# A change to a kernel

A Trainium2 kernel in Tile for eight cores. Each change is traced through the code before it is run; then its result is given, and at the end why.

## The inputs

From the reference program:

~~~python
kernel_name = 'mk_xattn_ffn_d2_seqx_r4_84fd2f'
~~~

The reference program's inputs, by name, type and shape, before any split over the cores:

~~~text
x: bfloat16 [8, 256, 256]
ctx_1024: bfloat16 [8, 256, 256]
L0_xattn_ifgate_w: bfloat16 [16, 768]
L0_xattn_ifgate_b: bfloat16 [16]
L0_xattn_outnorm_w: bfloat16 [256]
L0_ffn_w1: bfloat16 [1024, 256]
L0_ffn_b1: bfloat16 [1024]
L0_ffn_w2: bfloat16 [256, 1024]
L0_ffn_b2: bfloat16 [256]
L1_ffn_Wg: bfloat16 [256, 8]
L1_ffn_bg: bfloat16 [8]
L1_ffn_W1: bfloat16 [8, 256, 1024]
L1_ffn_b1: bfloat16 [8, 1024]
L1_ffn_W2: bfloat16 [8, 1024, 256]
L1_ffn_b2: bfloat16 [8, 256]
~~~

## The kernel

This version passes the check below. Parts that the changes do not touch are left out, as marked.

~~~python
import numpy as np
from contextlib import ExitStack
from concourse import bass, mybir
from concourse.masks import make_identity
F32 = mybir.dt.float32
BF = mybir.dt.bfloat16
H16 = mybir.dt.float16
ACT = mybir.ActivationFunctionType
OP = mybir.AluOpType
AX = mybir.AxisListType
MESH = ("core_a", "core_b", "hbm")
NEG = -30000.0
MAGIC = 1536.0
LOGF = float(np.log(np.float32(1.0 - 10 * 1e-8)))
SC = float(1.0 / np.sqrt(32.0))
LNEXP = "natural_log_exp_and_others"
def input_shard_spec():
    return {"x": (MESH, None, None), "ctx_1024": (MESH, None, None)}
def kernel(tc, ins, outs):
    nc = tc.nc
    V, S, T, G, Y = nc.vector, nc.scalar, nc.tensor, nc.gpsimd, nc.sync
    out = outs[0]
    with ExitStack() as es:
        cst = es.enter_context(tc.tile_pool(name="cst", bufs=1))
        wrk = es.enter_context(tc.tile_pool(name="wrk", bufs=1))
        rot = es.enter_context(tc.tile_pool(name="rot", bufs=2))
        psm = es.enter_context(tc.tile_pool(name="psm", bufs=5, space=bass.MemoryType.PSUM))
        psp = es.enter_context(tc.tile_pool(name="psp", bufs=2, space=bass.MemoryType.PSUM))
        psw = es.enter_context(tc.tile_pool(name="psw", bufs=1, space=bass.MemoryType.PSUM))
        pwarm = psw.tile([128, 512], F32, name="pwarm")
        def warm(n, w=512):
            for _ in range(n):
                T.matmul(pwarm[:, 0:w], lhsT=onesB[:], rhs=onesB[:, 0:1].to_broadcast([128, w]), start=True, stop=True)
        def bank(dt=F32, pool=None):
            n = 512 if dt == F32 else 1024
            return (pool or psm).tile([128, n], dt, tag="b", name="bk")
        def pbank(dt=F32):
            return bank(dt, psp)
        def after(inst):
            return tc.issue_after(getattr(inst, "ins", inst))
        acl = S.preload_act_table_set(LNEXP)
        x_in = cst.tile([128, 2, 256], BF, name="x_in")
        cx = cst.tile([128, 2, 258], BF, name="cx")
        ifw = cst.tile([128, 768], BF, name="ifw")
        V.memset(ifw[:].bitcast(F32), 0.0)
        ifb = cst.tile([1, 16], BF, name="ifb")
        w1n = cst.tile([128, 8, 256], BF, name="w1n")
        rows = cst.tile([1, 2, 256], BF, name="rows")
        w2n = cst.tile([128, 2, 1024], BF, name="w2n")
        b1r = cst.tile([128, 1024], BF, name="b1r")
        wg = cst.tile([128, 2, 8], BF, name="wg")
        bg = cst.tile([1, 8], BF, name="bg")
        mb1 = cst.tile([128, 8, 8], BF, name="mb1")
        mb2 = cst.tile([128, 256], BF, name="mb2")
        W1 = cst.tile([128, 8, 2, 1024], BF, name="W1")
        W2 = cst.tile([128, 8, 8, 256], BF, name="W2")
        Y.dma_start(out=x_in[:], in_=ins["x"][0].rearrange("(n p) d -> p n d", p=128))
        Y.dma_start(out=ifw[0:16, :], in_=ins["L0_xattn_ifgate_w"][:, :])
        Y.dma_start(out=cx[:, :, 0:256], in_=ins["ctx_1024"][0].rearrange("(n p) d -> p n d", p=128))
        Y.dma_start(out=ifb[:], in_=ins["L0_xattn_ifgate_b"].rearrange("(o f) -> o f", o=1))
        Y.dma_start(out=w1n[:], in_=ins["L0_ffn_w1"].rearrange("(n p) d -> p n d", p=128))
        Y.dma_start(out=rows[:, 0, :], in_=ins["L0_xattn_outnorm_w"].rearrange("(o f) -> o f", o=1))
        Y.dma_start(out=rows[:, 1, :], in_=ins["L0_ffn_b2"].rearrange("(o f) -> o f", o=1))
        Y.dma_start(out=w2n[:], in_=ins["L0_ffn_w2"].rearrange("(n p) d -> p n d", p=128))
        Y.dma_start(out=wg[:], in_=ins["L1_ffn_Wg"].rearrange("(n p) e -> p n e", p=128))
        Y.dma_start(out=bg[:], in_=ins["L1_ffn_bg"].rearrange("(o e) -> o e", o=1))
        with nc.allow_non_contiguous_dma(reason="small bias"):
            Y.dma_start(out=mb1[:], in_=ins["L1_ffn_b1"].rearrange("e (p j) -> p e j", j=8))
        ms = ExitStack()
        ms.enter_context(tc.manual_schedule(engines={mybir.EngineType.PE, mybir.EngineType.Activation, mybir.EngineType.DVE, mybir.EngineType.Pool}))
        onesf = cst.tile([128, 128], F32, name="onesf")
        V.memset(onesf[:], 1.0)
        onesb = cst.tile([1, 128], BF, name="onesb")
        V.memset(onesb[:], 1.0)
        idf = cst.tile([128, 128], F32, name="idf")
        G.affine_select(out=idf[:], in_=onesf[:], pattern=[[-1, 128]], base=0, channel_multiplier=1,
                        compare_op=OP.is_equal, fill=0.0)
        idb = cst.tile([128, 128], BF, name="idb")
        V.tensor_copy(idb[:], idf[:])
        utri = cst.tile([128, 128], H16, name="utri")
        G.affine_select(out=utri[:], in_=onesf[:], pattern=[[1, 128]], base=0, channel_multiplier=-1,
                        compare_op=OP.is_ge, fill=0.0)
        def cbias(v, name):
            t = cst.tile([128, 1], F32, name=name)
            V.memset(t[:], v)
            return t
# ... lines 87 to 90 left out
        KS = float(np.sqrt(32e-6))
        ebd = cbias(5e-5 / SC * KS, "ebd")
        ebm = cbias(float(-np.log(SC)), "ebm")
        idh = cst.tile([128, 128], H16, name="idh")
        V.tensor_copy(idh[:], idf[:])
        onesh = cst.tile([128, 128], H16, name="onesh")
        V.tensor_copy(onesh[:], onesf[:])
        onesB = cst.tile([128, 128], BF, name="onesB")
        V.tensor_copy(onesB[:], onesf[:])
        sel = cst.tile([128, 8], H16, name="sel")
        V.tensor_tensor(out=sel[:], in0=idh[:, 0:8], in1=idh[:, 64:72], op=OP.add)
        gspT = wrk.tile([128, 256], H16, name="gspT")
        G.memset(gspT[:].bitcast(F32), 0.0)
        G.memset(gspT[32:64, :], -1.0)
        R = cst.tile([128, 8, 256], H16, name="R")
        def rsel(q):
            S.copy(R[:, q * 2:q * 2 + 2, :], sel[:, q * 2:q * 2 + 2].unsqueeze(2).to_broadcast([128, 2, 256]))
        rsel(0)
        rsel(1)
        Gt = wrk.tile([128, 256], H16, name="Gt")
        G.memset(Gt[:].bitcast(F32), 0.0)
        kZ = cst.tile([128, 8, 256], BF, name="kZ")
        G.memset(kZ[:].rearrange("p a b -> p (a b)").bitcast(F32), 0.0)
        mk = cst.tile([128, 256], H16, name="mk")
        G.memset(mk[:].bitcast(F32), 0.0)
        G.affine_select(out=mk[:], in_=mk[:], pattern=[[1, 256]], base=0, channel_multiplier=-1,
                        compare_op=OP.is_ge, fill=NEG)
        nbig = cst.tile([8, 256], F32, name="nbig")
        G.memset(nbig[:], -3e38)
        va = cst.tile([128, 2, 8, 33], BF, name="va")
        G.memset(va[:, :, :, 32:33], 1.0)
        G.tensor_copy(va[:, :, :, 0:32], cx[:, :, 0:256].rearrange("p n (h d) -> p n h d", h=8))
        cT = cst.tile([128, 2, 256], BF, name="cT")
        cTf = cT[:].rearrange("p a b -> p (a b)")
        def kz(p, eng):
            eng.tensor_copy(kZ[p * 32:p * 32 + 32].rearrange("q (c h) s -> q c h s", c=2)[:, :, p, :], cT[p * 32:p * 32 + 32])
        iar = wrk.tile([128, 256], BF, name="iar")
        G.memset(iar[:].bitcast(F32), 0.0)
        G.memset(b1r[:].bitcast(F32), 0.0)
        G.memset(mb2[:].bitcast(F32), 0.0)
        G.memset(cx[:, :, 256:258], 1.0)
        gwb = wrk.tile([128, 2, 128], BF, name="gwb")
        G.memset(gwb[:].rearrange("p a b -> p (a b)").bitcast(F32), 0.0)
        dti = cst.tile([128, 256], F32, name="dti")
        G.iota(dti[:], pattern=[[1, 256]], base=0, channel_multiplier=-1, allow_small_or_imprecise_dtypes=True)
        for e in range(4):
            Y.dma_start(out=W1[:, e], in_=ins["L1_ffn_W1"][e].rearrange("(n p) f -> p n f", p=128))
            Y.dma_start(out=W2[:, e], in_=ins["L1_ffn_W2"][e].rearrange("(p j) d -> p j d", j=8))
        Y.dma_start(out=b1r[0:1, :], in_=ins["L0_ffn_b1"].rearrange("(o f) -> o f", o=1))
        Y.dma_start(out=b1r[64:65, :], in_=ins["L0_ffn_b1"].rearrange("(o f) -> o f", o=1))
        Y.dma_start(out=mb2[0:8, :], in_=ins["L1_ffn_b2"][:, :])
        for e in range(4, 8):
            Y.dma_start(out=W1[:, e], in_=ins["L1_ffn_W1"][e].rearrange("(n p) f -> p n f", p=128))
            Y.dma_start(out=W2[:, e], in_=ins["L1_ffn_W2"][e].rearrange("(p j) d -> p j d", j=8))
        def small(nm, n=1, dt=F32):
            return wrk.tile([128, n], dt, name=nm)
        class N:
            pass
        ter = cst.tile([128, 2, 2048], BF, name="ter")
        def ternary(wn, nm_, slot, idx, dsts):
# ... lines 151 to 153 left out
            o.be = cst.tile([128, 1], F32, name=nm_ + "be")
            o.ib = cst.tile([128, 1], F32, name=nm_ + "ib")
            cs = cst.tile([128, 1], F32, name=nm_ + "cs")
            def absv(eng=V):
                U16 = mybir.dt.uint16
                eng.tensor_scalar(out=o.ter.bitcast(U16), in0=fl.bitcast(U16), scalar1=0x7FFF, scalar2=None, op0=OP.bitwise_and)
            def colsum():
                o.pt = pbank()
                for q in range(16):
                    T.matmul(o.pt[:, 0:1], lhsT=o.ter[:, q * 128:(q + 1) * 128], rhs=onesB[:, 0:1], start=(q == 0), stop=(q == 15))
            def csum(eng):
                (S.copy if eng is S else V.tensor_copy)(cs[:], o.pt[:, 0:1])
            def total():
                T.matmul(o.pt[:, 1:2], lhsT=onesf[:], rhs=cs[:], start=True, stop=True)
            def beta():
                V.tensor_scalar(out=o.be[:], in0=o.pt[:, 1:2], scalar1=1.0 / 262144.0, scalar2=1e-5, op0=OP.mult, op1=OP.max)
                V.reciprocal(o.ib[:], o.be[:])
            def rnd(eng):
                eng.tensor_scalar(out=o.ter, in0=fl, scalar1=o.ib[:], scalar2=192.0, op0=OP.mult, op1=OP.add)
            def clip(eng):
                eng.tensor_scalar(out=o.ter, in0=o.ter, scalar1=193.0, scalar2=191.0, op0=OP.min, op1=OP.max)
            def tr(q):
                pt = pbank(BF)
                for j in range(8):
                    T.transpose(pt[:, j * 128:(j + 1) * 128], o.ter[:, idx(q, j)], idb[:])
                return pt
            def ev(q, h, pt, eng):
                d, src = dsts(q * 2 + h), pt[:, h * 512:(h + 1) * 512]
                if eng is S:
                    S.activation(out=d, in_=src, func=ACT.Copy, bias=-192.0)
                else:
                    V.tensor_scalar(out=d, in0=src, scalar1=-192.0, scalar2=None, op0=OP.add)
            o.csum, o.absv, o.colsum, o.total, o.beta, o.rnd, o.clip, o.tr, o.ev = csum, absv, colsum, total, beta, rnd, clip, tr, ev
            return o
        w1T = cst.tile([128, 2, 1024], BF, name="w1T")
        w2T = cst.tile([128, 8, 256], BF, name="w2T")
        gain = cst.tile([128, 256], F32, name="gain")
        b2b = cst.tile([128, 256], F32, name="b2b")
        def frows():
            pb = pbank()
            T.matmul(pb[:, :], lhsT=onesb[:], rhs=rows[:].rearrange("o a b -> o (a b)"), start=True, stop=True)
            S.activation(out=gain[:], in_=pb[:, 0:256], func=ACT.Identity, bias=one1[:])
            S.copy(b2b[:], pb[:, 256:512])
        def i1(k, f):
            return slice(f * 256 + k * 128, f * 256 + k * 128 + 128)
        def i2(q, j):
            ft, dh = q * 4 + j // 2, j % 2
            return slice(dh * 1024 + ft * 128, dh * 1024 + ft * 128 + 128)
        t1 = ternary(w1n, "w1", 0, i1, lambda q: w1T[:, q // 2, (q % 2) * 512:(q % 2) * 512 + 512])
        t2 = ternary(w2n, "w2", 1, i2, lambda q: w2T[:, q * 2:(q + 1) * 2, :].rearrange("p a b -> p (a b)"))
        kf = cst.tile([128, 2, 256], BF, name="kf")
        dec = cst.tile([128, 256], F32, name="dec")
        pk = cst.tile([128, 512], F32, name="pk")
        mvA = wrk.tile([128, 2, 2], F32, name="mvA")
        stA = wrk.tile([128, 2, 6], F32, name="stA")
        xn = wrk.tile([128, 2, 256], BF, name="xnA")
        for t in range(2):
            V.bn_stats(out=stA[:, t, :], in_=x_in[:, t, :])
        for t in range(2):
            V.bn_aggr(out=mvA[:, t, :], in_=stA[:, t, :])
        rsA = small("rsA", 2)
        S.activation(out=rsA[:], in_=mvA[:, :, 1], func=ACT.Ln, bias=e5[:], scale=1.0)
        S.activation(out=rsA[:], in_=rsA[:], func=ACT.Exp, scale=-0.5)
        warm(2)
        pw = pbank(BF)
        for k in range(6):
            T.transpose(pw[:, k * 128:(k + 1) * 128], ifw[:, k * 128:(k + 1) * 128], idb[:])
        ifT = cst.tile([128, 6, 16], BF, name="ifT")
        S.copy(ifT[:], pw[:, 0:768].rearrange("p (k g) -> p k g", k=6)[:, :, 0:16])
        pc = bank(BF)
        for c in range(2):
            for s in range(2):
                T.transpose(pc[:, c * 256 + s * 128: c * 256 + s * 128 + 128], cx[:, s, c * 128:(c + 1) * 128], idb[:])
        for t in range(2):
            V.tensor_scalar(out=xn[:, t, :], in0=x_in[:, t, :], scalar1=mvA[:, t, 0:1], scalar2=rsA[:, t:t + 1], op0=OP.subtract, op1=OP.mult)
        S.copy(cTf, pc[:, 0:512])
        rsel(2)
        rsel(3)
        kz(1, G)
        kz(3, G)
        warm(2, 256)
        pq = bank(BF)
        for t in range(2):
            for c in range(2):
                T.transpose(pq[:, c * 256 + t * 128:c * 256 + t * 128 + 128], xn[:, t, c * 128:(c + 1) * 128], idb[:])
        qT = wrk.tile([128, 2, 256], BF, name="qT")
        V.tensor_copy(qT[:].rearrange("p a b -> p (a b)"), pq[:, 0:512])
        kz(0, V)
        kz(2, V)
        G.tensor_scalar(out=pk[:], in0=cTf, scalar1=0.0, scalar2=None, op0=OP.max)
        warm(2, 256)
        pg = pbank()
        for t in range(2):
            sl = slice(t * 128, (t + 1) * 128)
            o = pg[:, t * 16:t * 16 + 16]
            T.matmul(o, lhsT=onesb[:], rhs=ifb[:], start=True, stop=False)
            for i, (k, c) in enumerate([(2, 0), (4, 0), (3, 1), (5, 1)]):
                T.matmul(o, lhsT=cT[:, c, sl], rhs=ifT[:, k, :], start=False, stop=False)
            for c in range(2):
                T.matmul(o, lhsT=qT[:, c, sl], rhs=ifT[:, c, :], start=False, stop=(c == 1))
        r = wrk.tile([128, 2, 16], F32, name="r")
        S.activation(out=r[:].rearrange("p a b -> p (a b)"), in_=pg[:, 0:32], func=ACT.Exp, scale=2.0 / 15.0)
        groups = [([0, 1], 0), ([2, 3], 0), ([4, 5], 0), ([6, 7], 0), ([0, 1, 2, 3], 1), ([4, 5, 6, 7], 1)]
        scs = [wrk.tile([128, 512], BF, name=f"sc{gi}") for gi in range(6)]
        pscs = {}
        def score(gi):
            heads, s = groups[gi]
            w = 256 if s == 0 else 128
            psc = bank()
            psv = psc[:].rearrange("p (h w) -> p h w", w=w)
            for i, h in enumerate(heads):
                T.matmul(psv[:, i, :], lhsT=kZ[:, h, s * 128:(s + 1) * 128], rhs=qT[:, h // 4, 256 - w:256], start=True, stop=True)
            pscs[gi] = psc
        def sc_ev(gi, eng):
            (S.copy if eng is S else V.tensor_copy)(scs[gi][:], pscs[gi][:])
        V.tensor_scalar(out=r[:], in0=r[:], scalar1=1.0, scalar2=None, op0=OP.add)
        V.reciprocal(r[:], r[:])
        warm(1, 256)
        score(0)
        score(1)
        warm(2, 256)
        sc_ev(0, S)
        ef = wrk.tile([128, 2, 8], F32, name="ef")
        S.activation(out=ef[:], in_=r[:, :, 8:16], func=ACT.Exp, scale=30.0, bias=mg15[:])
        L = wrk.tile([128, 2, 8], F32, name="L")
        S.activation(out=L[:], in_=ef[:], func=ACT.Ln, bias=one1[:], scale=1.0)
        ig = wrk.tile([128, 2, 8], F32, name="ig")
        V.tensor_scalar(out=ig[:], in0=r[:, :, 0:8], scalar1=-30.0, scalar2=15.0, op0=OP.mult, op1=OP.add)
        t1.absv()
        score(2)
        Lh = wrk.tile([128, 2, 2, 8], H16, name="Lh")
        V.tensor_copy(Lh[:, 0], L[:])
        V.tensor_tensor(out=Lh[:, 1], in0=L[:], in1=Lh[:, 0], op=OP.subtract)
        sc_ev(1, S)
        t1.colsum()
        warm(2, 256)
        pcs = pbank()
        for i in range(2):
            T.matmul(pcs[:, 0:8], lhsT=utri[:], rhs=Lh[:, i, 0, :], start=(i == 0), stop=(i == 1))
        for i in range(2):
            T.matmul(pcs[:, 8:16], lhsT=onesh[:], rhs=Lh[:, i, 0, :], start=(i == 0), stop=False)
        for i in range(2):
            T.matmul(pcs[:, 8:16], lhsT=utri[:], rhs=Lh[:, i, 1, :], start=False, stop=(i == 1))
        score(3)
        sc_ev(2, S)
        gs = wrk.tile([128, 2, 8], F32, name="gs")
        V.tensor_tensor(out=gs[:].rearrange("p a b -> p (a b)"), in0=ig[:].rearrange("p a b -> p (a b)"), in1=pcs[:, 0:16], op=OP.add)
        csb = wrk.tile([128, 2, 8], F32, name="csb")
        S.copy(csb[:].rearrange("p a b -> p (a b)"), pcs[:, 0:16])
        t2.absv()
        pgt = pbank()
        for t in range(2):
            T.transpose(pgt[0:8, t * 128:(t + 1) * 128], gs[:, t, :], idf[:])
        pgu = bank()
        for t in range(2):
            T.transpose(pgu[0:8, t * 128:(t + 1) * 128], gs[:, t, :], idf[:])
        score(4)
        S.copy(gspT[0:8, :], pgu[0:8, 0:256])
        V.tensor_tensor_scan(out=Gt[0:8, :], data0=pgt[0:8, 0:256], data1=nbig[:], initial=-3e38, op0=OP.max, op1=OP.max)
        sc_ev(3, S)
        sc_ev(4, S)
        V.tensor_tensor(out=gspT[64:72, :], in0=pgu[0:8, 0:256], in1=gspT[0:8, :], op=OP.subtract)
        score(5)
        t1.csum(S)
        sc_ev(5, S)
        def gd(h):
            V.tensor_scalar(out=R[32:40, h, :], in0=Gt[0:8, :], scalar1=idf[0:8, h:h + 1], scalar2=None, op0=OP.mult)
        for h in range(4):
            gd(h)
        sTs = []
        pas = {}
        def arg_mask(gi):
            heads, s = groups[gi]
            w = 256 if s == 0 else 128
            nh = len(heads)
            pa = bank()
            T.matmul(pa[:].rearrange("p (h w) -> p h w", w=w), lhsT=idh[:], rhs=mk[:, 0:w].unsqueeze(1).to_broadcast([128, nh, w]), start=True, stop=False)
            pas[gi] = pa
        def arg(gi):
            heads, s = groups[gi]
            w = 256 if s == 0 else 128
            T.matmul(pas[gi][:].rearrange("p (h w) -> p h w", w=w), lhsT=gspT[:, s * 128:(s + 1) * 128],
                     rhs=R[:, heads[0]:heads[-1] + 1, 256 - w:256], start=False, stop=True)
        for gi in range(4):
            arg_mask(gi)
        arg(0)
        t1.total()
        for gi, (heads, s) in enumerate(groups):
            w = 256 if s == 0 else 128
            if gi < 2:
                gd(gi * 2 + 4)
                gd(gi * 2 + 5)
            if gi == 0:
                t1.beta()
                t1.rnd(G)
            if gi == 3:
                t2.beta()
                t2.rnd(G)
            D = rot.tile([128, 512], BF, tag="D", name="D", bufs=3)
            S.activation(out=D[:], in_=pas[gi][:], func=ACT.Exp)
            if gi < 5:
                arg(gi + 1)
            if gi < 2:
                arg_mask(gi + 4)
            sT = wrk.tile([128, len(heads), w], BF, name=f"sT{gi}")
            V.tensor_tensor(out=sT[:].rearrange("p a b -> p (a b)"), in0=scs[gi][:], in1=D[:], op=OP.mult)
            sTs.append(sT)
            if gi == 0:
                t2.colsum()
                t2.csum(S)
            if gi == 1:
                t2.total()
        frows()
        pgn = pbank(H16)
        for t in range(2):
            T.transpose(pgn[:, t * 128:(t + 1) * 128], Gt[:, t * 128:(t + 1) * 128], idh[:])
        nm = wrk.tile([128, 2, 8], F32, name="nm")
        V.tensor_tensor(out=nm[:], in0=csb[:], in1=pgn[:, 0:256].rearrange("p (a b) -> p a b", a=2)[:, :, 0:8], op=OP.subtract)
        em = wrk.tile([128, 2, 8], F32, name="em")
        S.activation(out=em[:], in_=nm[:], func=ACT.Exp, bias=ebm[:], scale=1.0)
        t1.clip(V)
        t2.clip(V)
        x1 = wrk.tile([128, 2, 256], F32, name="x1")
        pvs = []
        for t in range(2):
            po = bank()
            pv = po[:, 0:264].rearrange("p (h d) -> p h d", d=33)
            for h in range(8):
                T.matmul(pv[:, h, :], lhsT=sTs[h // 2][:, h % 2, t * 128:(t + 1) * 128], rhs=va[:, 0, h, :], start=True, stop=(t == 0))
                if t == 1:
                    T.matmul(pv[:, h, :], lhsT=sTs[4 + h // 4][:, h % 4, :], rhs=va[:, 1, h, :], start=False, stop=True)
            pvs.append(pv)
        sq = wrk.tile([128, 2, 8, 32], F32, name="sqA")
        og = wrk.tile([128, 2, 8, 32], F32, name="ogA")
        d = wrk.tile([128, 2, 8], F32, name="dA")
        ss = wrk.tile([128, 2, 8], F32, name="ssA")
        wt = [t1.tr(0), t1.tr(1)]
        for t in range(2):
            pv = pvs[t]
            S.activation(out=sq[:, t], in_=pv[:, :, 0:32], func=ACT.Square)
            V.scalar_tensor_tensor(out=d[:, t], in0=pv[:, :, 32], scalar=-1.0, in1=em[:, t, :], op0=OP.mult, op1=OP.max)
        for t in range(2):
            V.tensor_tensor(out=d[:, t], in0=d[:, t], in1=pvs[t][:, :, 32], op=OP.max)
        S.activation(out=d[:], in_=d[:], func=ACT.Square, scale=KS, bias=ebd[:])
        t1.ev(0, 0, wt[0], S)
        for t in range(2):
            V.tensor_reduce(out=ss[:, t], in_=sq[:, t], axis=AX.X, op=OP.add)
        V.tensor_tensor(out=ss[:], in0=ss[:], in1=d[:], op=OP.add)
        S.activation(out=ss[:], in_=ss[:], func=ACT.Ln, scale=1.0 / 32.0)
        S.activation(out=ss[:], in_=ss[:], func=ACT.Exp, scale=-0.5)
        t1.ev(0, 1, wt[0], S)
        t1.ev(1, 0, wt[1], S)
        t1.ev(1, 1, wt[1], S)
        wt = [t2.tr(0), t2.tr(1)]
        warm(4)
        t2.ev(0, 0, wt[0], S)
        for t in range(2):
            V.tensor_tensor(out=og[:, t], in0=pvs[t][:, :, 0:32], in1=gain[:].rearrange("p (h d) -> p h d", d=32), op=OP.mult)
        for t in range(2):
            V.tensor_tensor(out=og[:, t], in0=og[:, t], in1=ss[:, t].unsqueeze(2).to_broadcast([128, 8, 32]), op=OP.mult)
            V.tensor_tensor(out=x1[:, t, :], in0=og[:, t].rearrange("p h d -> p (h d)"), in1=x_in[:, t, :], op=OP.add)
        def stats2(x, nm):
            st = wrk.tile([128, 2, 6], F32, name=nm + "st")
            mv = wrk.tile([128, 2, 2], F32, name=nm + "mv")
            for t in range(2):
                V.bn_stats(out=st[:, t, :], in_=x[:, t, :])
            for t in range(2):
                V.bn_aggr(out=mv[:, t, :], in_=st[:, t, :])
            return mv
        x1b = wrk.tile([128, 2, 256], F32, name="x1b")
        xc = wrk.tile([128, 2, 256], F32, name="xc")
        MB, cB, kB, ab, iab, icB, lnB = (wrk.tile([128, 2], F32, name=n) for n in ("MB", "cB", "kB", "abB", "iab", "icB", "lnB"))
        q1 = wrk.tile([128, 2, 256], H16, name="q1")
        q1T = wrk.tile([128, 2, 2, 128], BF, name="q1T")
        for t in range(2):
            G.tensor_tensor(out=x1b[:, t, :], in0=x1[:, t, :], in1=b2b[:], op=OP.add)
        mv = stats2(x1, "B")
        S.activation(out=lnB[:], in_=mv[:, :, 1], func=ACT.Ln, scale=1.0 + 1e-5, bias=e10[:])
        S.activation(out=icB[:], in_=lnB[:], func=ACT.Exp, scale=0.5)
        S.activation(out=cB[:], in_=lnB[:], func=ACT.Exp, scale=-0.5)
        S.activation(out=pk[:], in_=pk[:], func=ACT.Ln, bias=one1[:], scale=1.0)
        t2.ev(0, 1, wt[0], S)
        t2.ev(1, 0, wt[1], S)
        t2.ev(1, 1, wt[1], S)
        S.preload_act_table_set("gelu_and_others")
        warm(4)
        for t in range(2):
            V.tensor_scalar(out=xc[:, t, :], in0=x1[:, t, :], scalar1=mv[:, t, 0:1], scalar2=None, op0=OP.subtract)
        for t in range(2):
            V.tensor_reduce(out=MB[:, t:t + 1], in_=xc[:, t, :], axis=AX.X, op=OP.max, apply_absolute_value=True)
        V.tensor_scalar(out=MB[:], in0=MB[:], scalar1=1e-10, scalar2=1.0 / 127.0, op0=OP.max, op1=OP.mult)
        V.reciprocal(kB[:], MB[:])
        for t in range(2):
            V.tensor_scalar(out=q1[:, t, :], in0=xc[:, t, :], scalar1=kB[:, t:t + 1], scalar2=MAGIC, op0=OP.mult, op1=OP.add)
        V.scalar_tensor_tensor(out=iab[:], in0=kB[:], scalar=t1.ib[:], in1=icB[:], op0=OP.mult, op1=OP.mult)
        V.scalar_tensor_tensor(out=ab[:], in0=MB[:], scalar=t1.be[:], in1=cB[:], op0=OP.mult, op1=OP.mult)
        p1 = bank(H16)
        for t in range(2):
            for k in range(2):
                T.transpose(p1[:, t * 256 + k * 128:t * 256 + (k + 1) * 128], q1[:, t, k * 128:(k + 1) * 128], idh[:])
        pr = pbank()
        for t in range(2):
            T.transpose(pr[0:1, t * 128:(t + 1) * 128], iab[:, t:t + 1], idf[:])
        for t in range(2):
            V.tensor_scalar(out=q1T[:, t].rearrange("p a b -> p (a b)"), in0=p1[:, t * 256:(t + 1) * 256], scalar1=-MAGIC, scalar2=None, op0=OP.add)
        S.copy(iar[0:1, :], pr[0:1, 0:256])
        V.tensor_tensor(out=iar[64:65, :], in0=pr[0:1, 0:256], in1=iar[0:1, :], op=OP.subtract)
        V.scalar_tensor_tensor(out=pk[:], in0=cTf, scalar=0.0, in1=pk[:], op0=OP.min, op1=OP.add)
        hh = wrk.tile([128, 2, 1024], F32, name="hh")
        am = wrk.tile([128, 2, 2], F32, name="am")
        sqa = wrk.tile([128, 2, 2], F32, name="sqa")
        phs = []
        for t in range(2):
            for n in range(2):
                ph = bank()
                for k in range(2):
                    T.matmul(ph[:], lhsT=q1T[:, t, k, :], rhs=w1T[:, k, n * 512:(n + 1) * 512], start=(k == 0), stop=False)
                phs.append(ph)
            for n in range(2):
                T.matmul(phs[t * 2 + n][:], lhsT=iar[:, t * 128:(t + 1) * 128], rhs=b1r[:, n * 512:(n + 1) * 512], start=False, stop=True)
        warm(6)
        M2, s2, c2, k2_, ab2 = (wrk.tile([128, 2], F32, name=n) for n in ("M2", "s2", "c2", "k2", "ab2"))
        q2 = wrk.tile([128, 2, 1024], H16, name="q2")
        x2 = wrk.tile([128, 2, 256], F32, name="x2")
        q2T = wrk.tile([128, 2, 8, 128], BF, name="q2T")
        jkb = wrk.tile([128, 1024], BF, name="jkb")
        C2 = float(1e-5 * np.sqrt(1e-5))
        def amax(t, n):
            V.tensor_reduce(out=am[:, t, n:n + 1], in_=hh[:, t, n * 512:(n + 1) * 512], axis=AX.X, op=OP.max, apply_absolute_value=True)
        def mx(t, i):
            c1 = slice(t, t + 1)
            if i == 0:
                V.tensor_tensor(out=M2[:, c1], in0=am[:, t, 0:1], in1=am[:, t, 1:2], op=OP.max)
            elif i == 1:
                V.tensor_scalar(out=M2[:, c1], in0=M2[:, c1], scalar1=C2, scalar2=1.0 / 127.0, op0=OP.max, op1=OP.mult)
            else:
                V.reciprocal(k2_[:, c1], M2[:, c1])
        def quant(t):
            V.tensor_scalar(out=q2[:, t], in0=hh[:, t], scalar1=k2_[:, t:t + 1], scalar2=MAGIC, op0=OP.mult, op1=OP.add)
            p2 = bank(H16)
            for j in range(8):
                T.transpose(p2[:, j * 128:(j + 1) * 128], q2[:, t, j * 128:(j + 1) * 128], idh[:])
            return p2
        def qev(t, h, p2):
            V.tensor_scalar(out=q2T[:, t, h * 4:h * 4 + 4].rearrange("p a b -> p (a b)"), in0=p2[:, h * 512:(h + 1) * 512], scalar1=-MAGIC, scalar2=None, op0=OP.add)
        for t in range(2):
            for n in range(2):
                S.activation(out=hh[:, t, n * 512:(n + 1) * 512], in_=phs[t * 2 + n][:], func=ACT.Gelu, scale=ab[:, t:t + 1])
        for t in range(2):
            S.activation(out=jkb[:], in_=hh[:, t, :], func=ACT.Square, accum_out=s2[:, t:t + 1])
        S.preload_act_table_set(LNEXP)
        S.activation(out=c2[:], in_=s2[:], func=ACT.Ln, scale=1.0 / 1024.0, bias=e5[:])
        S.activation(out=c2[:], in_=c2[:], func=ACT.Exp, scale=-0.5)
        amax(0, 0)
        amax(0, 1)
# ... lines 509 to 516 left out
        mx(1, 2)
        warm(2)
        p2b = quant(1)
        qev(0, 0, p2a)
        qev(0, 1, p2a)
        qev(1, 0, p2b)
        S.activation(out=q2T[:, 1, 4:8].rearrange("p a b -> p (a b)"), in_=p2b[:, 512:1024], func=ACT.Copy, bias=-MAGIC)
        V.scalar_tensor_tensor(out=ab2[:], in0=M2[:], scalar=t2.be[:], in1=c2[:], op0=OP.mult, op1=OP.mult)
        pys = []
        for t in range(2):
            py = bank()
            for j in range(8):
                T.matmul(py[:, 0:256], lhsT=q2T[:, t, j, :], rhs=w2T[:, j, :], start=(j == 0), stop=(j == 7))
# ... lines 530 to 534 left out
        S.activation(out=dec[:], in_=dti[:], func=ACT.Exp, scale=LOGF)
        G.affine_select(out=dec[:], in_=dec[:], pattern=[[1, 256]], base=0, channel_multiplier=-1,
                        compare_op=OP.is_ge, fill=0.0)
        S.activation(out=kf[:].rearrange("p a b -> p (a b)"), in_=pk[:], func=ACT.Exp, scale=5.0)
        qf = wrk.tile([128, 2, 2, 128], BF, name="qf")
        rs_ = small("rsC", 2)
        x3 = wrk.tile([128, 2, 256], F32, name="x3")
        mv = stats2(x2, "C")
        S.activation(out=rs_[:], in_=mv[:, :, 1], func=ACT.Ln, bias=e5[:], scale=1.0)
        S.activation(out=rs_[:], in_=rs_[:], func=ACT.Exp, scale=-0.5)
        pp = wrk.tile([128, 2, 256], F32, name="pp")
        mm = wrk.tile([128, 2, 256], F32, name="mm")
        qn = wrk.tile([128, 2, 256], BF, name="qn")
# ... lines 548 to 565 left out
        for t in range(2):
# ... lines 567 to 570 left out
            C0 = wrk.tile([128, 256], BF, name=f"C0{t}")
# ... lines 572 to 589 left out
        xT = wrk.tile([128, 2, 256], BF, name="xT")
        xTl = wrk.tile([128, 2, 256], BF, name="xTl")
        rsD = small("rsD", 2)
        xh = wrk.tile([128, 2, 256], BF, name="xh")
        xl = wrk.tile([128, 2, 256], BF, name="xl")
        xf = wrk.tile([128, 2, 256], F32, name="xf")
        mv = stats2(x3, "D")
        S.activation(out=rsD[:], in_=mv[:, :, 1], func=ACT.Ln, bias=e5[:], scale=1.0)
        S.activation(out=rsD[:], in_=rsD[:], func=ACT.Exp, scale=-0.5)
# ... lines 599 to 606 left out
        mb1f = cst.tile([128, 8, 8], F32, name="mb1f")
        V.tensor_copy(mb1f[:], mb1[:])
        acc = wrk.tile([128, 2, 256], F32, name="acc")
        gw = wrk.tile([128, 2, 8], F32, name="gw")
        lg = wrk.tile([128, 2, 8], F32, name="lg")
        m8 = wrk.tile([128, 2, 8], F32, name="m8")
        df, th, wl = small("df", 2), small("thg", 2), small("wl", 2)
        ga = wrk.tile([128, 2, 8], F32, name="ga")
        gwT = wrk.tile([128, 256], BF, name="gwT")
        def gate1():
            for t in range(2):
                V.tensor_scalar(out=xf[:, t], in0=x3[:, t, :], scalar1=mv[:, t, 0:1], scalar2=rsD[:, t:t + 1], op0=OP.subtract, op1=OP.mult)
                V.tensor_tensor(out=xl[:, t, :], in0=xf[:, t], in1=xh[:, t, :], op=OP.subtract)
            pql = pbank(BF)
            for t in range(2):
                for k in range(2):
                    T.transpose(pql[:, k * 256 + t * 128:k * 256 + t * 128 + 128], xl[:, t, k * 128:(k + 1) * 128], idb[:])
            V.tensor_copy(xTl[:].rearrange("p a b -> p (a b)"), pql[:, 0:512])
# ... lines 625 to 637 left out
        def gate3():
            S.activation(out=th[:], in_=df[:], func=ACT.Tanh, scale=0.5)
            V.tensor_scalar(out=wl[:], in0=th[:], scalar1=-0.5, scalar2=0.5, op0=OP.mult, op1=OP.add)
            for t in range(2):
                V.tensor_scalar(out=ga[:, t, :], in0=lg[:, t, :], scalar1=m8[:, t, 0:1], scalar2=th[:, t:t + 1], op0=OP.is_ge, op1=OP.mult)
                V.tensor_scalar(out=gw[:, t, :], in0=lg[:, t, :], scalar1=m8[:, t, 1:2], scalar2=wl[:, t:t + 1], op0=OP.is_ge, op1=OP.mult)
            V.tensor_tensor(out=gw[:], in0=gw[:], in1=ga[:], op=OP.add)
            V.tensor_copy(gwb[:, :, 0:8], gw[:])
        def gate4():
            pgw = pbank(BF)
            for t in range(2):
                T.transpose(pgw[:, t * 128:(t + 1) * 128], gwb[:, t, :], idb[:])
            V.tensor_copy(gwT[:], pgw[:, 0:256])
            pbb = pbank()
            for t in range(2):
                T.matmul(pbb[:, t * 256:(t + 1) * 256], lhsT=gwT[:, t * 128:(t + 1) * 128], rhs=mb2[:], start=True, stop=True)
            V.tensor_tensor(out=acc[:].rearrange("p a b -> p (a b)"), in0=pbb[:], in1=x3[:].rearrange("p a b -> p (a b)"), op=OP.add)
        hTs = {}
        def up(e):
            hT = rot.tile([128, 8, 256], BF, tag="hT", name="hT", bufs=2)
# ... lines 658 to 668 left out
        obs = [wrk.tile([128, 256], BF, name=f"ob{t}") for t in range(2)]
        def down(e, ts=(0, 1)):
            hT = hTs[e]
            for t in ts:
                py = pbank()
                for j in range(8):
                    T.matmul(py[:, 0:256], lhsT=hT[:, j, t * 128:(t + 1) * 128], rhs=W2[:, e, j, :], start=(j == 0), stop=(j == 7))
                V.scalar_tensor_tensor(out=obs[t][:] if e == 7 else acc[:, t, :], in0=py[:, 0:256], scalar=gw[:, t, e:e + 1],
                                       in1=acc[:, t, :], op0=OP.mult, op1=OP.add)
# ... lines 678 to 703 left out
~~~

## The check

Each version is built for the chip and then run in the instruction-level simulator with its race detector on. The run must end, and the outputs must be finite and agree with the reference within bounds. A version can fail by a data race, a semaphore race, a deadlock, NaN or inf, wrong values, a read of memory that it has not written, or a refusal by the build. The simulator fills memory that was never written with NaN and refuses most reads of bytes that still belong to an earlier tile. Tile gives a tile its slot at its first write; tiles of one tag take their slots in the order in which the code first writes them, while other ready work may be reordered; a deadlock over slots is found when the kernel is built.

## Change 1, to the kernel above

~~~diff
--- before.py
+++ after.py
@@ -41,8 +41,7 @@
         acl = S.preload_act_table_set(LNEXP)
         x_in = cst.tile([128, 2, 256], BF, name="x_in")
         cx = cst.tile([128, 2, 258], BF, name="cx")
-        ifw = cst.tile([128, 768], BF, name="ifw")
-        V.memset(ifw[:].bitcast(F32), 0.0)
+        ifw = cst.tile([16, 768], BF, name="ifw")
         ifb = cst.tile([1, 16], BF, name="ifb")
         w1n = cst.tile([128, 8, 256], BF, name="w1n")
         rows = cst.tile([1, 2, 256], BF, name="rows")
@@ -55,7 +54,7 @@
         W1 = cst.tile([128, 8, 2, 1024], BF, name="W1")
         W2 = cst.tile([128, 8, 8, 256], BF, name="W2")
         Y.dma_start(out=x_in[:], in_=ins["x"][0].rearrange("(n p) d -> p n d", p=128))
-        Y.dma_start(out=ifw[0:16, :], in_=ins["L0_xattn_ifgate_w"][:, :])
+        Y.dma_start(out=ifw[:], in_=ins["L0_xattn_ifgate_w"][:, :])
         Y.dma_start(out=cx[:, :, 0:256], in_=ins["ctx_1024"][0].rearrange("(n p) d -> p n d", p=128))
         Y.dma_start(out=ifb[:], in_=ins["L0_xattn_ifgate_b"].rearrange("(o f) -> o f", o=1))
         Y.dma_start(out=w1n[:], in_=ins["L0_ffn_w1"].rearrange("(n p) d -> p n d", p=128))
@@ -100,12 +99,15 @@
         sel = cst.tile([128, 8], H16, name="sel")
         V.tensor_tensor(out=sel[:], in0=idh[:, 0:8], in1=idh[:, 64:72], op=OP.add)
         gspT = wrk.tile([128, 256], H16, name="gspT")
-        G.memset(gspT[:].bitcast(F32), 0.0)
-        G.memset(gspT[32:64, :], -1.0)
+        gsp = wrk.tile([128, 2, 128], H16, name="gsp")
+        G.memset(gsp[:].rearrange("p a b -> p (a b)").bitcast(F32), 0.0)
+        G.memset(gsp[:, :, 32:40], -1.0)
+        nones = cst.tile([128, 128], BF, name="nones")
+        G.memset(nones[:], -1.0)
         R = cst.tile([128, 8, 256], H16, name="R")
-        def rsel(q):
-            S.copy(R[:, q * 2:q * 2 + 2, :], sel[:, q * 2:q * 2 + 2].unsqueeze(2).to_broadcast([128, 2, 256]))
-        rsel(0)
+        def rsel(q, eng=S):
+            (S.copy if eng is S else eng.tensor_copy)(R[:, q * 2:q * 2 + 2, :], sel[:, q * 2:q * 2 + 2].unsqueeze(2).to_broadcast([128, 2, 256]))
+        rsel(0, V)
         rsel(1)
         Gt = wrk.tile([128, 256], H16, name="Gt")
         G.memset(Gt[:].bitcast(F32), 0.0)
@@ -119,20 +121,16 @@
         G.memset(nbig[:], -3e38)
         va = cst.tile([128, 2, 8, 33], BF, name="va")
         G.memset(va[:, :, :, 32:33], 1.0)
-        G.tensor_copy(va[:, :, :, 0:32], cx[:, :, 0:256].rearrange("p n (h d) -> p n h d", h=8))
         cT = cst.tile([128, 2, 256], BF, name="cT")
         cTf = cT[:].rearrange("p a b -> p (a b)")
         def kz(p, eng):
             eng.tensor_copy(kZ[p * 32:p * 32 + 32].rearrange("q (c h) s -> q c h s", c=2)[:, :, p, :], cT[p * 32:p * 32 + 32])
         iar = wrk.tile([128, 256], BF, name="iar")
-        G.memset(iar[:].bitcast(F32), 0.0)
         G.memset(b1r[:].bitcast(F32), 0.0)
         G.memset(mb2[:].bitcast(F32), 0.0)
         G.memset(cx[:, :, 256:258], 1.0)
         gwb = wrk.tile([128, 2, 128], BF, name="gwb")
-        G.memset(gwb[:].rearrange("p a b -> p (a b)").bitcast(F32), 0.0)
         dti = cst.tile([128, 256], F32, name="dti")
-        G.iota(dti[:], pattern=[[1, 256]], base=0, channel_multiplier=-1, allow_small_or_imprecise_dtypes=True)
         for e in range(4):
             Y.dma_start(out=W1[:, e], in_=ins["L1_ffn_W1"][e].rearrange("(n p) f -> p n f", p=128))
             Y.dma_start(out=W2[:, e], in_=ins["L1_ffn_W2"][e].rearrange("(p j) d -> p j d", j=8))
@@ -212,47 +210,63 @@
         for t in range(2):
             V.bn_aggr(out=mvA[:, t, :], in_=stA[:, t, :])
         rsA = small("rsA", 2)
+        warm(2)
+        px = bank(BF)
+        for t in range(2):
+            for c in range(2):
+                T.transpose(px[:, c * 256 + t * 128:c * 256 + t * 128 + 128], x_in[:, t, c * 128:(c + 1) * 128], idb[:])
+        xrT = wrk.tile([128, 2, 256], BF, name="xrT")
+        S.copy(xrT[:].rearrange("p a b -> p (a b)"), px[:, 0:512])
         S.activation(out=rsA[:], in_=mvA[:, :, 1], func=ACT.Ln, bias=e5[:], scale=1.0)
         S.activation(out=rsA[:], in_=rsA[:], func=ACT.Exp, scale=-0.5)
-        warm(2)
         pw = pbank(BF)
         for k in range(6):
-            T.transpose(pw[:, k * 128:(k + 1) * 128], ifw[:, k * 128:(k + 1) * 128], idb[:])
+            T.transpose(pw[:, k * 16:(k + 1) * 16], ifw[:, k * 128:(k + 1) * 128], idb[0:16, 0:16])
         ifT = cst.tile([128, 6, 16], BF, name="ifT")
-        S.copy(ifT[:], pw[:, 0:768].rearrange("p (k g) -> p k g", k=6)[:, :, 0:16])
+        V.tensor_copy(ifT[:].rearrange("p k g -> p (k g)"), pw[:, 0:96])
         pc = bank(BF)
         for c in range(2):
             for s in range(2):
                 T.transpose(pc[:, c * 256 + s * 128: c * 256 + s * 128 + 128], cx[:, s, c * 128:(c + 1) * 128], idb[:])
+        V.tensor_copy(cTf, pc[:, 0:512])
+        rsel(2)
+        pg = pbank()
+        for c in range(2):
+            T.matmul(pg[:, 64:80], lhsT=nones[:], rhs=ifT[:, c, :], start=(c == 0), stop=(c == 1))
+        for t in range(2):
+            for c in range(2):
+                T.matmul(pg[:, t * 16:t * 16 + 16], lhsT=xrT[:, c, t * 128:(t + 1) * 128], rhs=ifT[:, c, :], start=(c == 0), stop=(c == 1))
+        warm(1, 256)
+        for t in range(2):
+            sl = slice(t * 128, (t + 1) * 128)
+            o = pg[:, 32 + t * 16:48 + t * 16]
+            T.matmul(o, lhsT=onesb[:], rhs=ifb[:], start=True, stop=False)
+            for i, (k, c) in enumerate([(2, 0), (4, 0), (3, 1), (5, 1)]):
+                T.matmul(o, lhsT=cT[:, c, sl], rhs=ifT[:, k, :], start=False, stop=(i == 3))
+        sw = wrk.tile([128, 16], F32, name="sw")
+        V.tensor_copy(sw[:], pg[:, 64:80])
         for t in range(2):
             V.tensor_scalar(out=xn[:, t, :], in0=x_in[:, t, :], scalar1=mvA[:, t, 0:1], scalar2=rsA[:, t:t + 1], op0=OP.subtract, op1=OP.mult)
-        S.copy(cTf, pc[:, 0:512])
-        rsel(2)
-        rsel(3)
+        r = wrk.tile([128, 2, 16], F32, name="r")
+        for t in range(2):
+            V.scalar_tensor_tensor(out=r[:, t], in0=sw[:], scalar=mvA[:, t, 0:1], in1=pg[:, t * 16:t * 16 + 16], op0=OP.mult, op1=OP.add)
+        for t in range(2):
+            V.scalar_tensor_tensor(out=r[:, t], in0=r[:, t], scalar=rsA[:, t:t + 1], in1=pg[:, 32 + t * 16:48 + t * 16], op0=OP.mult, op1=OP.add)
+        S.activation(out=r[:], in_=r[:], func=ACT.Exp, scale=2.0 / 15.0)
         kz(1, G)
         kz(3, G)
-        warm(2, 256)
+        G.tensor_copy(va[:, :, :, 0:32], cx[:, :, 0:256].rearrange("p n (h d) -> p n h d", h=8))
+        G.tensor_scalar(out=pk[:], in0=cTf, scalar1=0.0, scalar2=None, op0=OP.max)
+        rsel(3, G)
+        G.memset(iar[:].bitcast(F32), 0.0)
+        G.memset(gwb[:].rearrange("p a b -> p (a b)").bitcast(F32), 0.0)
+        G.iota(dti[:], pattern=[[1, 256]], base=0, channel_multiplier=-1, allow_small_or_imprecise_dtypes=True)
         pq = bank(BF)
         for t in range(2):
             for c in range(2):
                 T.transpose(pq[:, c * 256 + t * 128:c * 256 + t * 128 + 128], xn[:, t, c * 128:(c + 1) * 128], idb[:])
         qT = wrk.tile([128, 2, 256], BF, name="qT")
-        V.tensor_copy(qT[:].rearrange("p a b -> p (a b)"), pq[:, 0:512])
-        kz(0, V)
-        kz(2, V)
-        G.tensor_scalar(out=pk[:], in0=cTf, scalar1=0.0, scalar2=None, op0=OP.max)
-        warm(2, 256)
-        pg = pbank()
-        for t in range(2):
-            sl = slice(t * 128, (t + 1) * 128)
-            o = pg[:, t * 16:t * 16 + 16]
-            T.matmul(o, lhsT=onesb[:], rhs=ifb[:], start=True, stop=False)
-            for i, (k, c) in enumerate([(2, 0), (4, 0), (3, 1), (5, 1)]):
-                T.matmul(o, lhsT=cT[:, c, sl], rhs=ifT[:, k, :], start=False, stop=False)
-            for c in range(2):
-                T.matmul(o, lhsT=qT[:, c, sl], rhs=ifT[:, c, :], start=False, stop=(c == 1))
-        r = wrk.tile([128, 2, 16], F32, name="r")
-        S.activation(out=r[:].rearrange("p a b -> p (a b)"), in_=pg[:, 0:32], func=ACT.Exp, scale=2.0 / 15.0)
+        warm(1, 256)
         groups = [([0, 1], 0), ([2, 3], 0), ([4, 5], 0), ([6, 7], 0), ([0, 1, 2, 3], 1), ([4, 5, 6, 7], 1)]
         scs = [wrk.tile([128, 512], BF, name=f"sc{gi}") for gi in range(6)]
         pscs = {}
@@ -268,25 +282,21 @@
             (S.copy if eng is S else V.tensor_copy)(scs[gi][:], pscs[gi][:])
         V.tensor_scalar(out=r[:], in0=r[:], scalar1=1.0, scalar2=None, op0=OP.add)
         V.reciprocal(r[:], r[:])
-        warm(1, 256)
+        V.tensor_copy(qT[:].rearrange("p a b -> p (a b)"), pq[:, 0:512])
+        kz(0, V)
         score(0)
-        score(1)
-        warm(2, 256)
-        sc_ev(0, S)
         ef = wrk.tile([128, 2, 8], F32, name="ef")
         S.activation(out=ef[:], in_=r[:, :, 8:16], func=ACT.Exp, scale=30.0, bias=mg15[:])
         L = wrk.tile([128, 2, 8], F32, name="L")
         S.activation(out=L[:], in_=ef[:], func=ACT.Ln, bias=one1[:], scale=1.0)
         ig = wrk.tile([128, 2, 8], F32, name="ig")
         V.tensor_scalar(out=ig[:], in0=r[:, :, 0:8], scalar1=-30.0, scalar2=15.0, op0=OP.mult, op1=OP.add)
-        t1.absv()
-        score(2)
         Lh = wrk.tile([128, 2, 2, 8], H16, name="Lh")
         V.tensor_copy(Lh[:, 0], L[:])
         V.tensor_tensor(out=Lh[:, 1], in0=L[:], in1=Lh[:, 0], op=OP.subtract)
-        sc_ev(1, S)
-        t1.colsum()
-        warm(2, 256)
+        sc_ev(0, S)
+        kz(2, V)
+        t1.absv()
         pcs = pbank()
         for i in range(2):
             T.matmul(pcs[:, 0:8], lhsT=utri[:], rhs=Lh[:, i, 0, :], start=(i == 0), stop=(i == 1))
@@ -294,28 +304,30 @@
             T.matmul(pcs[:, 8:16], lhsT=onesh[:], rhs=Lh[:, i, 0, :], start=(i == 0), stop=False)
         for i in range(2):
             T.matmul(pcs[:, 8:16], lhsT=utri[:], rhs=Lh[:, i, 1, :], start=False, stop=(i == 1))
-        score(3)
-        sc_ev(2, S)
+        score(1)
         gs = wrk.tile([128, 2, 8], F32, name="gs")
         V.tensor_tensor(out=gs[:].rearrange("p a b -> p (a b)"), in0=ig[:].rearrange("p a b -> p (a b)"), in1=pcs[:, 0:16], op=OP.add)
+        V.tensor_copy(gsp[:, :, 0:8], gs[:])
+        V.tensor_tensor(out=gsp[:, :, 64:72], in0=gs[:], in1=gsp[:, :, 0:8], op=OP.subtract)
         csb = wrk.tile([128, 2, 8], F32, name="csb")
         S.copy(csb[:].rearrange("p a b -> p (a b)"), pcs[:, 0:16])
-        t2.absv()
+        sc_ev(1, S)
+        score(2)
         pgt = pbank()
         for t in range(2):
             T.transpose(pgt[0:8, t * 128:(t + 1) * 128], gs[:, t, :], idf[:])
-        pgu = bank()
-        for t in range(2):
-            T.transpose(pgu[0:8, t * 128:(t + 1) * 128], gs[:, t, :], idf[:])
+        pgu = bank(H16)
+        for t in range(2):
+            T.transpose(pgu[:, t * 128:(t + 1) * 128], gsp[:, t, :], idh[:])
+        S.copy(gspT[:], pgu[:, 0:256])
+        V.tensor_tensor_scan(out=Gt[0:8, :], data0=pgt[0:8, 0:256], data1=nbig[:], initial=-3e38, op0=OP.max, op1=OP.max)
+        t1.colsum()
+        score(3)
         score(4)
-        S.copy(gspT[0:8, :], pgu[0:8, 0:256])
-        V.tensor_tensor_scan(out=Gt[0:8, :], data0=pgt[0:8, 0:256], data1=nbig[:], initial=-3e38, op0=OP.max, op1=OP.max)
+        score(5)
+        sc_ev(2, S)
         sc_ev(3, S)
-        sc_ev(4, S)
-        V.tensor_tensor(out=gspT[64:72, :], in0=pgu[0:8, 0:256], in1=gspT[0:8, :], op=OP.subtract)
-        score(5)
         t1.csum(S)
-        sc_ev(5, S)
         def gd(h):
             V.tensor_scalar(out=R[32:40, h, :], in0=Gt[0:8, :], scalar1=idf[0:8, h:h + 1], scalar2=None, op0=OP.mult)
         for h in range(4):
@@ -334,35 +346,39 @@
             w = 256 if s == 0 else 128
             T.matmul(pas[gi][:].rearrange("p (h w) -> p h w", w=w), lhsT=gspT[:, s * 128:(s + 1) * 128],
                      rhs=R[:, heads[0]:heads[-1] + 1, 256 - w:256], start=False, stop=True)
-        for gi in range(4):
+        for gi in range(3):
             arg_mask(gi)
+        t1.total()
         arg(0)
-        t1.total()
         for gi, (heads, s) in enumerate(groups):
             w = 256 if s == 0 else 128
-            if gi < 2:
-                gd(gi * 2 + 4)
-                gd(gi * 2 + 5)
-            if gi == 0:
-                t1.beta()
-                t1.rnd(G)
-            if gi == 3:
-                t2.beta()
-                t2.rnd(G)
             D = rot.tile([128, 512], BF, tag="D", name="D", bufs=3)
             S.activation(out=D[:], in_=pas[gi][:], func=ACT.Exp)
             if gi < 5:
                 arg(gi + 1)
+            if gi < 3:
+                arg_mask(gi + 3)
+            if gi == 0:
+                sc_ev(4, S)
+                t1.beta()
+                t1.rnd(G)
+            if gi == 1:
+                sc_ev(5, S)
             if gi < 2:
-                arg_mask(gi + 4)
+                gd(gi * 2 + 4)
+                gd(gi * 2 + 5)
             sT = wrk.tile([128, len(heads), w], BF, name=f"sT{gi}")
             V.tensor_tensor(out=sT[:].rearrange("p a b -> p (a b)"), in0=scs[gi][:], in1=D[:], op=OP.mult)
             sTs.append(sT)
             if gi == 0:
+                t2.absv()
                 t2.colsum()
+            if gi == 2:
                 t2.csum(S)
-            if gi == 1:
                 t2.total()
+            if gi == 3:
+                t2.beta()
+                t2.rnd(G)
         frows()
         pgn = pbank(H16)
         for t in range(2):
@@ -372,7 +388,6 @@
         em = wrk.tile([128, 2, 8], F32, name="em")
         S.activation(out=em[:], in_=nm[:], func=ACT.Exp, bias=ebm[:], scale=1.0)
         t1.clip(V)
-        t2.clip(V)
         x1 = wrk.tile([128, 2, 256], F32, name="x1")
         pvs = []
         for t in range(2):
@@ -395,23 +410,21 @@
         for t in range(2):
             V.tensor_tensor(out=d[:, t], in0=d[:, t], in1=pvs[t][:, :, 32], op=OP.max)
         S.activation(out=d[:], in_=d[:], func=ACT.Square, scale=KS, bias=ebd[:])
-        t1.ev(0, 0, wt[0], S)
         for t in range(2):
             V.tensor_reduce(out=ss[:, t], in_=sq[:, t], axis=AX.X, op=OP.add)
         V.tensor_tensor(out=ss[:], in0=ss[:], in1=d[:], op=OP.add)
         S.activation(out=ss[:], in_=ss[:], func=ACT.Ln, scale=1.0 / 32.0)
         S.activation(out=ss[:], in_=ss[:], func=ACT.Exp, scale=-0.5)
+        t1.ev(0, 0, wt[0], S)
         t1.ev(0, 1, wt[0], S)
         t1.ev(1, 0, wt[1], S)
         t1.ev(1, 1, wt[1], S)
-        wt = [t2.tr(0), t2.tr(1)]
-        warm(4)
-        t2.ev(0, 0, wt[0], S)
         for t in range(2):
             V.tensor_tensor(out=og[:, t], in0=pvs[t][:, :, 0:32], in1=gain[:].rearrange("p (h d) -> p h d", d=32), op=OP.mult)
         for t in range(2):
             V.tensor_tensor(out=og[:, t], in0=og[:, t], in1=ss[:, t].unsqueeze(2).to_broadcast([128, 8, 32]), op=OP.mult)
             V.tensor_tensor(out=x1[:, t, :], in0=og[:, t].rearrange("p h d -> p (h d)"), in1=x_in[:, t, :], op=OP.add)
+        warm(6)
         def stats2(x, nm):
             st = wrk.tile([128, 2, 6], F32, name=nm + "st")
             mv = wrk.tile([128, 2, 2], F32, name=nm + "mv")
@@ -432,9 +445,6 @@
         S.activation(out=icB[:], in_=lnB[:], func=ACT.Exp, scale=0.5)
         S.activation(out=cB[:], in_=lnB[:], func=ACT.Exp, scale=-0.5)
         S.activation(out=pk[:], in_=pk[:], func=ACT.Ln, bias=one1[:], scale=1.0)
-        t2.ev(0, 1, wt[0], S)
-        t2.ev(1, 0, wt[1], S)
-        t2.ev(1, 1, wt[1], S)
         S.preload_act_table_set("gelu_and_others")
         warm(4)
         for t in range(2):
@@ -458,7 +468,7 @@
             V.tensor_scalar(out=q1T[:, t].rearrange("p a b -> p (a b)"), in0=p1[:, t * 256:(t + 1) * 256], scalar1=-MAGIC, scalar2=None, op0=OP.add)
         S.copy(iar[0:1, :], pr[0:1, 0:256])
         V.tensor_tensor(out=iar[64:65, :], in0=pr[0:1, 0:256], in1=iar[0:1, :], op=OP.subtract)
-        V.scalar_tensor_tensor(out=pk[:], in0=cTf, scalar=0.0, in1=pk[:], op0=OP.min, op1=OP.add)
+        t2.clip(V)
         hh = wrk.tile([128, 2, 1024], F32, name="hh")
         am = wrk.tile([128, 2, 2], F32, name="am")
         sqa = wrk.tile([128, 2, 2], F32, name="sqa")
@@ -471,7 +481,8 @@
                 phs.append(ph)
             for n in range(2):
                 T.matmul(phs[t * 2 + n][:], lhsT=iar[:, t * 128:(t + 1) * 128], rhs=b1r[:, n * 512:(n + 1) * 512], start=False, stop=True)
-        warm(6)
+        wt = [t2.tr(0), t2.tr(1)]
+        warm(2)
         M2, s2, c2, k2_, ab2 = (wrk.tile([128, 2], F32, name=n) for n in ("M2", "s2", "c2", "k2", "ab2"))
         q2 = wrk.tile([128, 2, 1024], H16, name="q2")
         x2 = wrk.tile([128, 2, 256], F32, name="x2")
@@ -499,6 +510,9 @@
         for t in range(2):
             for n in range(2):
                 S.activation(out=hh[:, t, n * 512:(n + 1) * 512], in_=phs[t * 2 + n][:], func=ACT.Gelu, scale=ab[:, t:t + 1])
+        for q in range(2):
+            for h in range(2):
+                t2.ev(q, h, wt[q], S)
         for t in range(2):
             S.activation(out=jkb[:], in_=hh[:, t, :], func=ACT.Square, accum_out=s2[:, t:t + 1])
         S.preload_act_table_set(LNEXP)
@@ -521,6 +535,7 @@
         qev(0, 1, p2a)
         qev(1, 0, p2b)
         S.activation(out=q2T[:, 1, 4:8].rearrange("p a b -> p (a b)"), in_=p2b[:, 512:1024], func=ACT.Copy, bias=-MAGIC)
+        V.scalar_tensor_tensor(out=pk[:], in0=cTf, scalar=0.0, in1=pk[:], op0=OP.min, op1=OP.add)
         V.scalar_tensor_tensor(out=ab2[:], in0=M2[:], scalar=t2.be[:], in1=c2[:], op0=OP.mult, op1=OP.mult)
         pys = []
         for t in range(2):
~~~

### Trace

1. Hunks in order.
- `ifw` shrinks from [128,768] to [16,768] and loses its memset; the DMA now fills all of it.
- `gspT` loses both memsets. New tiles `gsp` [128,2,128] fp16 and `nones` [128,128] bf16. `rsel` takes an engine.
- The `va` copy and the `iar`, `gwb` and `dti` fills move later on Pool.
- The gate preactivation is rebuilt: `px`/`xrT`, narrow `pw`, `pg` with three column regions, `sw`, and `r` from two vector steps.
- Scores 0 to 5, their evictions, `kz(2)`, `absv` and `colsum` are reordered; `pgu` becomes an fp16 transpose of `gsp`.
- The argument loop has three masks ahead instead of four; `sc_ev(4)`, `sc_ev(5)`, `gd(4..7)` and the t2 calls move.
- `t2.clip`, `t2.tr`, `t2.ev` and the last `pk` step move later; warm counts change.

2. Narrow weight transpose. `T.transpose(pw[:, k * 16:(k + 1) * 16], ifw[:, k * 128:(k + 1) * 128], idb[0:16, 0:16])`: the input is 16 partitions by 128, so the output is 128 by 16, with a 16x16 identity. For k=0 the columns are 0:16, for k=5 they are 80:96, and the copy reads `pw[:, 0:96]`. Does a paired 2-byte transpose write spill? The Trainium skill's PSUM page says such transposes fill 4-byte words by pairs, and are right for unit step, even length and aligned starts. 16 elements at byte offsets 32k satisfy that. No unwritten byte is read, since `ifw[:]` is filled by its DMA.

3. Gate algebra. Before: `qT` (normalised x) times `ifT` chunks 0 and 1, plus the context terms and bias. Now `pg[:, 64:80]` holds -sum of W, because `nones` is -1 and `rhs=ifT[:, c, :]` runs over c=0,1. `pg[:, t*16:...]` holds x·W. The first vector step forms mean·(-sum W)+x·W; the second multiplies by `rsA` and adds `pg[:, 32+t*16:48+t*16]`, which holds bias plus context terms. That equals rs·(x-mean)·W + rest. For t=1 the columns are 16:32 and 48:64; none overlaps 64:80. `xrT` is a bf16 copy of bf16 data, so it loses nothing.

4. Does one group's start damage another in the `pg` bank? The groups run one after another: c=0 start and c=1 stop for 64:80, then each t, then each context group with `start=True` on the bias matmul and `stop=(i == 3)`. `first_mm` clears bits, not data, and none of the groups is open when another starts. All values survive. Each vector step has one PSUM tensor input (`in1`), and `sw` was copied to SBUF first, so the two-PSUM-input hazard does not arise.

5. Order on the first part. PE: px, pw, pc, 64:80 sums (need `ifT` from DVE), x·W (needs `xrT` from ACT), context (needs `cT` from DVE), pq (needs `xn`). DVE: stats, `ifT`, `cTf`, `sw`, `xn`, `r`. ACT: `xrT`, `rsA`, `rsel(2)`, Exp of `r`. DVE's `sw` waits for PE work whose DVE inputs are earlier in DVE's order; `xn` waits for `rsA`, which needs only `mvA`. There is no cycle.

6. `gsp`. Pool zeroes it and sets columns 32:40 to -1; DVE writes 0:8 (high part) and 64:72 (remainder). Transposed: rows 0:8 high, 32:40 -1, 64:72 low, the rest 0. The old `gspT` had -1 on rows 32:64. Does the loss on rows 40:64 matter? `sel` is `idh[:, 0:8]` plus `idh[:, 64:72]`, zero on rows 8:64, and `gd` writes only `R[32:40, ...]`. Rows 40:64 of `R` are zero, so the product is unchanged. `S.copy(gspT[:], pgu[:, 0:256])` covers all 128 rows and 256 columns, so the dropped memsets leave nothing unwritten. `pgu`, `gsp` and `idh` are all fp16.

7. `R`. `rsel(0, V)`, `rsel(1)` and `rsel(2)` on ACT, `rsel(3, G)` on Pool cover heads 0:8. Pool reads and writes SBUF only. `gd(6)` overwrites rows 32:40 after the Pool copy in code order, and Tile tracks that write-after-write.

8. Scores. score(0) uses heads 0,1: `kz(0, V)` and `kz(1, G)` precede it. score(1) uses heads 2,3: `kz(2, V)` stands before the pcs block, `kz(3, G)` earlier. score(2) and score(3) use heads 4 to 7, filled by the same `kz` calls, as each p covers c=0 and c=1. All operands precede their use.

9. psm, five slots. First writes: px, pc, pq, sc0, sc1, sc2, pgu, sc3, sc4, sc5, pas0, pas1, pas2, pas3, pas4, pas5. px to sc1 fill the slots. sc2 needs px freed (`xrT`), pgu needs pc (`cTf`), sc3 needs pq (`qT`), sc4 needs `sc_ev(0)`, sc5 needs `sc_ev(1)`. pas0 to pas2 need `sc_ev(2)`, the `gspT` copy and `sc_ev(3)`, all on ACT before the first D. Now sc4, sc5 and pas0 to pas2 hold five slots. `arg_mask(3)` needs pas0 (first Exp) or sc4 (`sc_ev(4)`, next on ACT). That Exp needs only `arg(0)`, which PE issued earlier. At gi=1, pas4 needs pas1 or sc5; at gi=2, pas5 needs another drained slot. Was one mask fewer ahead the thing that keeps this open? Yes: with four, the fourth would have preceded both frees.

10. `gd` timing. Before the loop: heads 0 to 3. arg(0) and arg(1) use heads 0 to 3. `gd(4)` and `gd(5)` are at gi=0, arg(2) at gi=1. `gd(6)` and `gd(7)` are at gi=1, arg(3) at gi=2. arg(4) and arg(5) come later. `scs[4]` and `scs[5]` are filled at gi=0 and gi=1, read at gi=4 and 5.

11. psp, two slots, up to the t2 transposes: pw, pg, pcs, pgt, t1.pt, t2.pt, frows, pgn, two t1.tr, pr, two t2.tr. pcs needs `ifT` done; pgt needs the `r` steps; t1.pt needs `gs` and `csb`; t2.pt can take pgt's slot after the scan. `t1.beta` at gi=0 frees t1.pt for frows; `t2.beta` at gi=3 or the frows evictions free pgn's slot. pr follows all t1 evictions. t2.tr(0), t2.tr(1) need the last t1 eviction and both `iar` reads of pr, all earlier. They stay held until `t2.ev` after the Gelus; the printed PE work meanwhile takes `bank()` and `pwarm`. Lines 509 to 516 are not shown.

12. t1 and t2 order. `t1.csum(S)` precedes `t1.total()`, then beta, rnd on Pool, clip. t2: absv, colsum at gi=0, csum and total at gi=2, beta and rnd at gi=3, clip after `iar`, then tr. `w2T` is written by `t2.ev` before the `py` matmuls. `t2.ev` uses `ACT.Copy` with the gelu set active; the ScalarE page says copy is filler in every set. The body of `ternary` is partly hidden.

13. Late fills. `iar` memset precedes `S.copy(iar[0:1, :])`; `gwb` precedes gate3; `dti` precedes the `dec` Exp; the `va` copy precedes the value matmuls. `pk`: max on Pool, Ln on ACT, then the moved min-add on DVE, still before the `kf` Exp. Growth is about 1.9 KiB per partition; with hidden tiles the whole sum cannot be formed.

14. Weighing. No step ended in a fault. The riskiest new access is the full read of `gspT` without its memsets, closed by `S.copy(gspT[:], pgu[:, 0:256])`; next is the PSUM slot rotation, closed by `for gi in range(3):` with `sc_ev(4, S)` behind the first Exp. Remaining doubt lies in the hidden lines and space. The forecast is that the version passes.

Verdict before the run: it passes the check (chance of passing: 86 in 100).

### Result

The version passed the check.

## Why change 1 passed

A near version read memory that it had not written, or went out of bounds:

~~~text
concourse.bass_interp.WorkerFailure: Worker process crashed during simulation: 1 (exit code 1), 2 (exit code 1), 3 (exit code 1), 4 (exit code 1), 5 (exit code 1), 6 (exit code 1), 7 (exit code 1), 8 (exit code 1)
Worker 1 raised RuntimeError: Attempt to read data for sbuf tensor R_177 (id: 38) accessed memory that's partially uninitialized
(The other workers' errors are in this exception's `raised`, and on stderr.)
~~~

From that version to this one:

~~~diff
--- before.py
+++ after.py
@@ -107,5 +107,5 @@
         R = cst.tile([128, 8, 256], H16, name="R")
         def rsel(q, eng=S):
-            (S.copy if eng is S else V.tensor_copy)(R[:, q * 2:q * 2 + 2, :], sel[:, q * 2:q * 2 + 2].unsqueeze(2).to_broadcast([128, 2, 256]))
+            (S.copy if eng is S else eng.tensor_copy)(R[:, q * 2:q * 2 + 2, :], sel[:, q * 2:q * 2 + 2].unsqueeze(2).to_broadcast([128, 2, 256]))
         rsel(0, V)
         rsel(1)
@@ -258,4 +258,5 @@
         G.tensor_copy(va[:, :, :, 0:32], cx[:, :, 0:256].rearrange("p n (h d) -> p n h d", h=8))
         G.tensor_scalar(out=pk[:], in0=cTf, scalar1=0.0, scalar2=None, op0=OP.max)
+        rsel(3, G)
         G.memset(iar[:].bitcast(F32), 0.0)
         G.memset(gwb[:].rearrange("p a b -> p (a b)").bitcast(F32), 0.0)
~~~

The place is `R[:, 6:8, :]`, the selector rows for heads 6 and 7. `R` gets no memset. Its 128 partitions are filled by four calls, `rsel(0, V)`, `rsel(1)`, `rsel(2)` and `rsel(3, G)`, two heads each. `gd(6)` and `gd(7)` write only `R[32:40, h, :]`, which is 8 partitions. The argument matmul reads all 128 as `rhs=R[:, heads[0]:heads[-1] + 1, 256 - w:256]`.

The near version lacks `rsel(3, G)`. There heads 6 and 7 hold data on partitions 32 to 39 and nothing elsewhere. That fits the message, "sbuf tensor R_177 (id: 38) accessed memory that's partially uninitialized". The message names the tensor but not the reader. The reader is likely `arg(3)`, whose group is `[6, 7]`; `arg(5)` reads the same heads later.

In the kernel before the change, a plain `rsel(3)` on the Scalar engine gave that cover. The change removes it there and puts `rsel(3, G)` in Pool's list, ahead of `gd(6)` and `gd(7)` in code order.

The deciding rule comes from the check and the message: a matmul that reads SBUF bytes that were never written stops the run. The other 120 partitions need their zeros and ones even where the matching rows of `gspT` are zero.

On a chip. No chip run of this version is shown, and a pass in the simulator leaves that open.

The trace in hindsight. Step 7 decided it: it counts the four `rsel` calls to "cover heads 0:8", and step 10 places `gd(6)` and `gd(7)` before `arg(3)`. Step 14 ranked the `gspT` read as riskiest; the near run points to `R`.

Step 9 is false in one clause: "at gi=1, pas4 needs pas1 or sc5". By then `arg(0)`'s bank has been drained by the first Exp and score 4's by `sc_ev(4, S)`; pas3 took one, so pas4 can take the other.

Step 13's growth is a little high: `gsp`, `nones`, `xrT` and `sw` add 512, 256, 1,024 and 64 bytes, which is 1,856 bytes or about 1.8 KiB per partition.

Step 12 rests partly on the hidden body of `ternary`, step 11 on the hidden lines 509 to 516, and step 13 forms no space total. The pass settles these for the simulator and the build only.

To carry over. When a change moves or re-engines the calls that fill a tile in parts, count that every part is still written before its first full-width read, since later writes to a few partitions do not cover the rest.
